# A change to a kernel

A Trainium2 kernel in raw Bass. Each change is traced through the code before it is run; then its result is given, and at the end why.

## The inputs

The reference program's inputs, by name, type and shape:

~~~text
x: float32 [4096, 128]
adj: float32 [4096, 4096]
L0_gnn_W: float32 [128, 128]
L0_gnn_b: float32 [128]
L1_gnn_W_msg: float32 [128, 128]
L1_gnn_b_msg: float32 [128]
L1_gnn_W_ih: float32 [384, 128]
L1_gnn_W_hh: float32 [384, 128]
L1_gnn_b_ih: float32 [384]
L1_gnn_b_hh: float32 [384]
L2_gnn_W_in: float32 [128, 128]
L2_gnn_W_out: float32 [128, 128]
L3_gnn_t: float32 [1]
L3_gnn_alpha: float32 [1]
L3_gnn_W: float32 [128, 128]
L3_gnn_b: float32 [128]
~~~

## The kernel

This version passes the check below. Parts that the changes do not touch are left out, as marked.

~~~python
import concourse.bass as bass
from concourse import mybir
from contextlib import ExitStack
import itertools
N = 4096
F = 128
P = 128
GC = 1024
NG = N // GC
GB = GC // P
NB = N // P
JB = 2
VU = GC // (JB * P)
NU = NB // JB
BANK = 512
CH = GC // BANK
CB = BANK // P
RAW = 7
HIGH = 6
PRODUCT_LAG = 6
EPS = 1e-5
L0, L1, L2, L2T, L3 = range(5)
LAYER = [0, 1, 2, 2, 3]
SWEEP_ORDER = ("0F 0F 0F 0S 0F 10 0S 0S 0S 0V 0S 0V 0D 1V 0V 0S 10 0D 0S 1S 0V 0V 0D 10 1S 0D 1S 10 20 1V 20 20 30 1S 30 1S 2S 1V 1S 20 1S 21 21 1V 21 2S 30 1V 30 2S 21 31 2V 31 2S 31 31 2V 2S 32 2V 3V 32 3S 32 3S 32 3S")
PARTS = ([(g, [k]) for g in range(2) for k in range(VU)] + [(2, [0, 1]), (2, [2, 3])] + [(3, [0, 1, 2, 3])])
SUMS_ON = {"S": "rows by act", "V": "rows by dve", "F": "rows by fold"}
HELD = VU
def first_summed(i):
    return i + ("%dF" % i in SWEEP_ORDER)
# ... lines 30 to 41 left out
        elif what in SUMS_ON:
# ... lines 43 to 46 left out
PASSES = [[(2, 2, [L0]), (3, 3, [L0]), (2, 3, [L0]), (1, 1, [L0]), (1, 3, [L0, L1]), (1, 2, [L0, L1]), (0, 3, [L0, L1]), (0, 2, [L0, L1]), (0, 1, [L0]), (0, 1, [L1])], [(2, 3, [L1]), (3, 2, [L1]), (0, 0, [L1]), (2, 1, [L1]), (1, 1, [L1]), (1, 0, [L1]), (2, 2, [L1]), (2, 0, [L1, L2]), (3, 0, [L1, L2]), (3, 3, [L1]), (3, 1, [L1, L2])], [(3, 1, [L2T]), (3, 0, [L2T]), (3, 2, [L2T]), (2, 0, [L2T]), (2, 1, [L2T]), (3, 3, [L2T]), (3, 2, [L2]), (3, 3, [L2]), (2, 3, [L2T]), (2, 2, [L2T]), (2, 2, [L2]), (2, 1, [L2]), (2, 3, [L2, L3]), (1, 2, [L2T]), (1, 1, [L2T]), (1, 2, [L2]), (1, 3, [L2T]), (1, 0, [L2T]), (1, 1, [L2]), (1, 2, [L3]), (1, 3, [L2]), (1, 3, [L3]), (1, 0, [L2]), (0, 3, [L2T]), (0, 0, [L2T]), (0, 1, [L2T]), (0, 2, [L2T]), (0, 1, [L2, L3]), (0, 2, [L2, L3]), (0, 3, [L2]), (0, 0, [L2]), (0, 3, [L3])], [(3, 3, [L3]), (3, 1, [L3]), (1, 1, [L3]), (1, 0, [L3]), (3, 2, [L3]), (3, 0, [L3]), (2, 2, [L3]), (0, 0, [L3]), (2, 1, [L3]), (2, 0, [L3])]]
def visits():
    out, seen = [], set()
    for g, j, products in itertools.chain(*PASSES):
        first = products != [L2T] and (g, j) not in seen
        if first:
            seen.add((g, j))
        out.append((g, j, products, "cols" if first else ""))
    return out
VISITS = visits()
SWEEP = len(sweep())
LOADS = sweep() + [(g, j, k, products, sums) for g, j, products, sums in VISITS for k in range(VU)]
UNITS = len(LOADS)
ALL = sorted((g, j, k) for g in range(NG) for j in range(NG) for k in range(VU))
for _p in (L0, L1, L2, L2T, L3):
    assert sorted((g, j, k) for g, j, k, ps, _ in LOADS if _p in ps) == ALL
for _kind in ("rows", "cols"):
    assert sorted((g, j, k) for g, j, k, _, sums in LOADS if sums.startswith(_kind)) == ALL
COLUMNS_DONE = 1 + max(unit for unit, load in enumerate(LOADS) if load[4] == "cols")
PART_OF = {(g, k): n for n, (g, ks) in enumerate(PARTS) for k in ks}
SUMMED = [[u for u in range(SWEEP) if LOADS[u][0] == g and LOADS[u][2] in ks and LOADS[u][4] in (SUMS_ON["S"], SUMS_ON["V"])]
          for g, ks in PARTS]
PART_END = [1 + max(us) for us in SUMMED]
FIRST_PART = [min(n for n, (g, _) in enumerate(PARTS) if g == i) for i in range(NG)]
LAST_PART = [max(n for n, (g, _) in enumerate(PARTS) if g == i) for i in range(NG)]
assert PART_END == sorted(PART_END)
SHARED = [[u for u in range(SWEEP) if LOADS[u][0] == g and LOADS[u][4] == "rows"] for g in range(NG)]
FOLDS = [[u for u in range(SWEEP) if LOADS[u][0] == g and LOADS[u][4] == SUMS_ON["F"]] for g in range(NG)]
SHARED_END = [1 + max(us, default=-1) for us in SHARED]
assert SHARED_END[1:] == sorted(SHARED_END[1:])
SUMS_ENDED = [{how: sum(load[4] == how for load in LOADS[:end]) for how in SUMS_ON.values()} for end in PART_END]
def slots():
    out, used, held_by = [], [-1] * (RAW + HELD), [-1] * HELD
    for unit, (g, j, k, products, sums) in enumerate(LOADS):
# ... lines 81 to 93 left out
SLOT = slots()
LOADED = [unit for unit in range(UNITS) if LOADS[unit][4] != "held"]
def landings(unit):
    return sum(SLOT[u] == SLOT[unit] for u in LOADED if u <= unit)
def last_use_before(unit):
    return max((u for u in range(unit) if SLOT[u] == SLOT[unit]), default=None)
def same_kind_before(unit):
    return sum(load[4] == LOADS[unit][4] for load in LOADS[:unit])
PASS_ENDS = [SWEEP + VU * sum(len(p) for p in PASSES[:n]) for n in range(len(PASSES) + 1)]
SAVED_AFTER = {(L1, 3, 2)}
class Run:
    def __init__(self, p, g, first):
        self.p, self.g, self.first, self.last = p, g, first, first
    @property
    def closed(self):
        return self.last + 1
def runs():
    out, open_run = [], {}
    for v, (g, j, k, products, _) in enumerate(LOADS):
# ... lines 113 to 126 left out
    before = [None, None]
# ... lines 128 to 134 left out
RUNS = runs()
HANDED_ON = {r.before: r for r in sorted(RUNS, key=lambda r: r.first)
             if r.before is not None and r.first == r.before.closed and r.before.last >= SWEEP}
OPENED_BY_CHUNK = {r.first for r in HANDED_ON.values()}
CLOSED_BY_CHUNK = {r.last for r in HANDED_ON} | {UNITS - 1}
LAST_RUN = max(RUNS, key=lambda r: r.last)
assert LAST_RUN.p == L3 and LOADS[UNITS - 1][3] == [L3] and UNITS - 1 not in OPENED_BY_CHUNK
HANDED_NO = {r: n for n, r in enumerate(sorted(HANDED_ON, key=lambda r: (r.last, HANDED_ON[r].p, r.p)) + [LAST_RUN])}
TURN_AT = {L1: 0, L3: 0}
PROJECT_AT = {L0: 2, L2: 3, L2T: 1, L3: 4}
SPLIT_WEIGHTS_AT = 19
SELF_LOW_AT = 3
MSG_LOW_AT = 3
MSG_AT = 1
GATES_AT = (3, 6)
MIX_AT = 9
TAKE_AT = 2
TAKE_LATER = {(L2, 1, False): -3, (L2T, 3, False): -1, (L3, 1, True): 1, (L1, 1, True): -1, (L0, 1, False): -1, (L3, 3, False): -3, (L3, 2, False): 2, (L0, 0, False): 1, (L2T, 1, False): 1, (L2, 3, False): 2, (L2, 0, False): -1, (L2, 0, True): 1, (L2T, 3, True): -1, (L3, 0, True): 2, (L3, 2, True): -1, (L2T, 2, True): 1, (L3, 3, True): -1, (L2T, 1, True): -1, (L1, 0, True): -1, (L1, 2, False): -2, (L3, 0, False): 1}
SCALE_AT = {L2: 6, L2T: 6, L3: 7}
HIGH_AT = {L0: 9, L1: 16, L2: 14}
ACT_NORM_AT = {L1: (16, 16), L2: (12, 13)}
ACT_MSG_AT = 3
ACT_GATES_AT = (6, 9)
ACT_NEW_AT = (7, 10)
OWN_AT = {L1: 0, L3: -5}
ADD_OWN_AT = (1, 2)
LAST_OWN_AT = (-4, -3, -1)
RESIDUAL_AT = {L0: 5, L1: 12, L2: 6, L2T: 6, L3: 7}
STATS_AT = {L0: (5, 5), L1: (12, 13), L2: (6, 6)}
NORM_AT = {L0: 7, L1: 14, L2: 9}
LOW_AT = {L0: 8, L1: 16, L2: 14}
DVE_NEW_AT = (6, 9)
DVE_MIX_AT = (7, 10)
DEGREES_AT = 25
ROW_STATS_AT = (1, 2, 2, -2)
ROW_COPY_AT = (18, 3, 2, 1)
ROW_SPREAD_AT = (0, 3, 2, 1)
ROW_BASE_AT = (3, 4, 4, 2)
PART_SUM_AT = [3, 1, 1, 0, 3, 1, 2, 0, 0, 0, 1]
PART_HIGH_AT = [0, 1, 2, 2, 5, 5, 2, 2, 2, 3, 3]
PART_LOW_AT = [2, 1, 2, 1, 1, 4, 2, 3, 3, 3, 3]
ROW_BASE = [max(PART_END[FIRST_PART[g]] - 1, SHARED_END[g] + ROW_BASE_AT[g]) for g in range(NG)]
PART_SUM = [max(PART_END[n] + PART_SUM_AT[n], ROW_BASE[g]) for n, (g, _) in enumerate(PARTS)]
for _at in ([0] * len(PARTS), PART_HIGH_AT, PART_LOW_AT):
    assert sorted(range(len(PARTS)), key=lambda n: (PART_SUM[n] + _at[n], n)) == list(range(len(PARTS)))
BIAS_AT = [SWEEP + at for at in (27, 27, 6, 12)]
# ... lines 181 to 183 left out
X_AFTER = (4, 1, 36, 38)
PARAMS_AFTER = 60
SPAN = {L0: 3, L1: 11, L2: 5, L2T: 1, L3: 1}
TAIL = 19
class Epilogue:
    def __init__(self, run, start):
        self.run, self.p, self.g, self.start = run, run.p, run.g, start
        run.epilogue = self
def epilogues():
    out, free = [], 0
    for r in sorted((r for r in RUNS if r.final), key=lambda r: (r.last, r.p)):
        out.append(Epilogue(r, max(r.closed, free)))
        free = out[-1].start + SPAN[r.p]
    return out
EPILOGUES = epilogues()
def shifts_before(k):
    return sum(NORM_OF[LAYER[e.p] + 1, e.g] < k for e in EPILOGUES if e.p in ACT_NORMED)
def before(e, products):
    return sum(x.p in products for x in EPILOGUES[:EPILOGUES.index(e)])
PROJ = (L0, L2, L2T, L3)
SELF = (L1, L3)
ACT_SCALED = (L2, L2T, L3)
ACT_NORMED = (L1, L2)
NORM = (L0, L1, L2)
NORM_OF = {}
# ... lines 209 to 211 left out
SPLIT_NO = {}
for _u in range(UNITS):
    if LOADS[_u][3]:
        SPLIT_NO[_u] = len(SPLIT_NO)
def splits_before(unit):
    return sum(u < unit for u in SPLIT_NO)
def takes(on_vector):
    out = {}
    for r in sorted(RUNS, key=lambda r: (take_unit(r), r.last, not r.final, r.p)):
        if r.has_partial == on_vector:
            out[r] = len(out)
    return out
def take_unit(r):
    start = r.epilogue.start if r.final and r.p != L1 else r.closed
    return start + TAKE_AT + TAKE_LATER.get((r.p, r.g, r.final), 0)
ACT_TAKES, DVE_TAKES = takes(False), takes(True)
W0, WMSG, WIH, WHH, WIN, WOUT, W3 = 0, 1, 2, 5, 8, 9, 10
NPAR = 11
WEIGHT = {L0: W0, L2: WIN, L2T: WOUT, L3: W3}
BR0, BR3 = 0, 1
BMSG, BIH, BHH = 0, 1, 4
NCOL = 7
def build_gnn(nc, x_in, a_rows, a_cols, params, rows, alpha, out):
    F32, F32R = mybir.dt.float32, mybir.dt.float32r
    ACT = mybir.ActivationFunctionType
    ALU = mybir.AluOpType
    AX = mybir.AxisListType
    ctx = ExitStack()
    with ctx:
        def sb(name, shape, dt=F32):
            return ctx.enter_context(nc.sbuf_tensor(name, shape, dt))
        def sem(name):
            return ctx.enter_context(nc.semaphore(name))
        with nc.sbuf_tensor("raw", [P, RAW, JB * GC], F32) as raw:
            pass
        a_low = sb("a_low", [P, RAW, JB * GC], F32R)
        a_high = sb("a_high", [P, HIGH, GC], F32R)
        x = sb("x", [P, NB, F])
        with nc.sbuf_tensor("held", [P, HELD, JB * GC], F32) as held:
            pass
        with nc.sbuf_tensor("held_low", [P, HELD, JB * GC], F32R) as held_low:
            pass
        h_high = [None, sb("h_high1", [P, NB, F], F32R)]
        h_low = [None, sb("h_low1", [P, NB, F], F32R)]
        h_high[0] = sb("h_high0", [P, NB, F], F32R)
        h_low[0] = sb("h_low0", [P, NB, F], F32R)
        partial = [sb(f"partial{i}", [P, GC]) for i in range(NG)]
        with nc.sbuf_tensor("par", [P, NPAR * P + NCOL], F32) as par:
# ... lines 260 to 265 left out
        with nc.sbuf_tensor("ybuf", [P, 2 * GC], F32) as ybuf:
# ... lines 267 to 306 left out
        acc = ctx.enter_context(nc.psum_tensor("acc", [P, 2, GC], F32))
        E = ctx.enter_context(nc.psum_tensor("E", [P, 4, BANK], F32))
        def landed_in(unit):
            slot = SLOT[unit]
            return raw[:, slot, :] if slot < RAW else held[:, slot - RAW, :]
        def low_in(unit):
            slot = SLOT[unit]
            return a_low[:, slot, :] if slot < RAW else held_low[:, slot - RAW, :]
        def bank(i):
            return E[:, i, :]
        def banks(i):
            return E[:, i:i + 2, :].rearrange("p a b -> p (a b)")
        def row_bank(g):
            return 2 * (g % 2)
        def row_sums(g):
            return bank(row_bank(g))[:, 0:GB]
        def part(n):
            g, ks = PARTS[n]
            return slice(g * GB + ks[0] * JB, g * GB + (ks[-1] + 1) * JB)
        def w(i):
            return par[:, bass.ts(i, P)]
        def gate_high(i):
            return gates_high[:, bass.ts(i - WIH, P)]
        def gate_low(i):
            return par_low[:, bass.ts(i, P)]
        def group(t, g):
            return t[:, g * GB:(g + 1) * GB, :]
        halves = [range(GB // 2), range(GB // 2, GB)]
        def pieces(e):
            if e.run is LAST_RUN:
                return [(True, range(0, CB)), (False, range(CB, GB))]
            return [(False, range(GB))]
        def blocks(flat):
            return flat.rearrange("p (b f) -> p b f", f=F)
        def partial_of(p, g):
            return partial[g - 2 if p == L2 else g]
# ... lines 343 to 348 left out
        act_half = sem("act_half")
        dve_half = sem("dve_half")
        pe_high = sem("pe_high")
        pe_half = sem("pe_half")
        first_chunk_closed = sem("first_chunk_closed")
        act_take = sem("act_take")
        dve_take = sem("dve_take")
        act_summed = sem("act_summed")
        dve_summed = sem("dve_summed")
# ... lines 358 to 393 left out
        msg_low_ready = sem("msg_low_ready")
        gate_weights = sem("gate_weights")
        projected = sem("projected")
        first_projected = sem("first_projected")
        scaled = sem("scaled")
        first_scaled = sem("first_scaled")
        biased = sem("biased")
        x_new = sem("x_new")
        first_x_new = sem("first_x_new")
        msg_done = sem("msg_done")
        msg_ready = sem("msg_ready")
        gates_done = sem("gates_done")
# ... lines 406 to 415 left out
        def wait(eng, semaphore, count):
            if count > 0:
                eng.wait_ge(semaphore, count)
        def sum_taken(eng, run, chunk=CH - 1):
            if run.has_partial:
                wait(eng, dve_take, CH * DVE_TAKES[run] + chunk + 1)
            else:
                wait(eng, act_take, CH * ACT_TAKES[run] + chunk + 1)
        def sum_closed(eng, run, chunk):
            if chunk == 0 and run in HANDED_NO:
                eng.wait_ge(first_chunk_closed, HANDED_NO[run] + 1)
            else:
                eng.wait_ge(pe_half, JB * splits_before(run.closed))
        def first_run(p, g):
            return next(r for r in RUNS if (r.p, r.g) == (p, g))
        def final_run(p, g):
            return next(r for r in RUNS if (r.p, r.g) == (p, g) and r.final)
        def partial_free(eng, r):
            if r.p == L1 and not r.has_partial:
                sum_taken(eng, final_run(L0, r.g))
            elif r.p == L2:
                wait(eng, msg_done, r.g - 2 + 1)
            elif r.p == L3 and r.g == 2:
                wait(eng, msg_done, 3)
            elif r.p == L3:
                sum_taken(eng, final_run(L2, 3 if r.g == 1 else 2))
        def workspace_free(eng, e):
            wait(eng, projected, before(e, PROJ))
            wait(eng, mix_turned, before(e, (L1,)))
        block = ctx.enter_context(nc.Block())
        @block.sync
        def _(sp):
            for n, unit in enumerate(LOADED):
# ... lines 449 to 456 left out
                if old is not None:
                    if LOADS[old][3]:
                        sp.wait_ge(pe_half, JB * (SPLIT_NO[old] + 1))
                    elif LOADS[old][4] == SUMS_ON["S"]:
                        sp.wait_ge(act_summed, same_kind_before(old) + 1)
                    else:
                        sp.wait_ge(dve_summed, same_kind_before(old) + 1)
                if SLOT[unit] >= RAW:
                    assert unit < SWEEP
                sp.dma_start(landed_in(unit), source).then_inc(landed[SLOT[unit]], 16)
                if n in X_AFTER:
                    i = X_AFTER.index(n)
                    sp.dma_start(group(x, i), group(x_in, i)).then_inc(x_loaded[i], 16)
                if n == PARAMS_AFTER:
                    sp.dma_start(par[:, :], params).then_inc(params_in, 16)
                    for r in range(2):
                        sp.dma_start(brow[:, r, :], rows[r:r + 1, :].partition_broadcast(P)).then_inc(rows_in, 16)
                    sp.dma_start(alpha_col[:, :], alpha.partition_broadcast(P)).then_inc(rows_in, 16)
            for e in EPILOGUES:
                if e.p == L3:
                    for first, blocks_of in pieces(e):
                        if first:
                            sp.wait_ge(first_x_new, 1)
                        else:
                            sp.wait_ge(x_new, before(e, PROJ) + 1)
                        mine = slice(e.g * GB + blocks_of.start, e.g * GB + blocks_of.stop)
                        sp.dma_start(out[:, mine, :], x[:, mine, :]).then_inc(stored, 16)
            sp.wait_ge(stored, 16 * sum(len(pieces(e)) for e in EPILOGUES if e.p == L3))
        @block.gpsimd
        def _(pool):
# ... lines 487 to 492 left out
            def reciprocal_std(k):
                pool.wait_ge(var_ready, k + 1)
                nc.gpsimd.tensor_tensor(rstd[:, :], veps[:, :], mhalf[:, 0:GB], ALU.pow).then_inc(rstd_ready, 1)
# ... lines 496 to 508 left out
        def _(act):
# ... lines 510 to 512 left out
            def normalize(k, g, half):
                act.wait_ge(shift_ready, shifts_before(k) + 1)
                act.wait_ge(part_done, len(PARTS))
                wait(act, h_ready, k)
                for b in halves[half]:
                    last = nc.scalar.activation(tn[:, bass.ts(b, F)], x[:, g * GB + b, :], ACT.Relu,
                                                scale=rstd[:, b:b + 1], bias=shift[:, b:b + 1])
                if half == 1:
                    last.then_inc(normed, 1)
            def high_part(k, layer, g):
                act.wait_ge(normed, k + 1)
                nc.scalar.activation(group(h_high[layer % 2], g), blocks(tn), ACT.Relu).then_inc(high_ready, 1)
# ... lines 525 to 537 left out
            def take(r):
# ... lines 539 to 544 left out
                for c in range(CH):
# ... lines 546 to 550 left out
                    else:
                        nc.scalar.copy(target[:, mine], acc[:, r.bank, mine]).then_inc(act_take, 1)
            def take_self(e):
                act.wait_ge(self_turned, before(e, SELF) + 1)
                workspace_free(act, e)
                wait(act, gates_done, CH * before(e, (L1,)))
                nc.scalar.copy(self_high[:, :], banks(2)).then_inc(selfT_high, 1)
                nc.scalar.copy(hsT, banks(2)).then_inc(selfT_ready, 1)
            def scale_projection(e):
                wait(act, x_new, before(e, PROJ))
                act.wait_ge(degrees_done, 2 if e.p == L2T else 1)
                for first, blocks_of in pieces(e):
                    if first:
                        act.wait_ge(first_projected, 1)
                    else:
                        act.wait_ge(projected, before(e, PROJ) + 1)
                    for b in blocks_of:
                        last = nc.scalar.activation(upd[:, bass.ts(b, F)], bank(b // CB)[:, bass.ts(b % CB, P)], ACT.Copy,
                                                    scale=scale[e.p][:, e.g * GB + b:e.g * GB + b + 1])
                    last.then_inc(first_scaled if first else scaled, 1)
            def message(e):
                act.wait_ge(msg_done, before(e, (L1,)) + 1)
                wait(act, projected, before(e, PROJ))
                wait(act, gates_done, CH * before(e, (L1,)))
                nc.scalar.activation(msg_high[:, :], banks(0), ACT.Relu, bias=cols[:, BMSG:BMSG + 1]).then_inc(msg_ready, 1)
                nc.scalar.activation(msgT, banks(0), ACT.Relu, bias=cols[:, BMSG:BMSG + 1]).then_inc(msg_ready, 1)
            def gates(q):
                act.wait_ge(gates_done, q + 1)
                wait(act, mixed, q)
                nc.scalar.activation(gate_r, bank(2), ACT.Sigmoid, bias=gbias[:, 0:1]).then_inc(r_ready, 1)
                nc.scalar.activation(gate_z, bank(3), ACT.Sigmoid, bias=gbias[:, 1:2]).then_inc(z_ready, 1)
            def new_state(q):
                act.wait_ge(new_sum, q + 1)
                nc.scalar.activation(new_n, new_n, ACT.Tanh, bias=cols[:, BIH + 2:BIH + 3]).then_inc(n_ready, 1)
            def epilogue(e, at):
                if at == TAKE_AT and e.p == L1:
                    take_self(e)
                if e.p in ACT_SCALED and at == SCALE_AT[e.p]:
                    scale_projection(e)
                if e.p == L1:
                    if at == ACT_MSG_AT:
                        message(e)
                    for c in range(CH):
                        q = CH * before(e, (L1,)) + c
                        if at == ACT_GATES_AT[c]:
                            gates(q)
                        if at == ACT_NEW_AT[c]:
                            new_state(q)
                if e.p in ACT_NORMED:
                    for half in range(2):
                        if at == ACT_NORM_AT[e.p][half]:
                            normalize(before(e, NORM), e.g, half)
                if e.p in NORM and at == HIGH_AT[e.p]:
                    high_part(before(e, NORM), LAYER[e.p] + 1, e.g)
# ... lines 605 to 640 left out
        def _(dve):
            done = [0]
            def step(ins):
                done[0] += 1
                ins.then_inc(small, 1)
                dve.wait_ge(small, done[0])
# ... lines 647 to 660 left out
            def normalize(k, g):
                dve.wait_ge(rstd_ready, k + 1)
                for b in range(GB):
                    last = nc.vector.tensor_scalar(tn[:, bass.ts(b, F)], x[:, g * GB + b, :], mv[:, b, 0:1],
                                                   rstd[:, b:b + 1], ALU.subtract, ALU.mult)
                last.then_inc(normed, 1)
            def mean_shift(k):
                dve.wait_ge(rstd_ready, k + 1)
                nc.vector.scalar_tensor_tensor(out=shift[:, :], in0=mv[:, :, 0], scalar=-1.0, in1=rstd[:, :],
                                               op0=ALU.mult, op1=ALU.mult).then_inc(shift_ready, 1)
            def low_part(k, layer, g):
                dve.wait_ge(high_ready, k + 1)
                nc.vector.scalar_tensor_tensor(out=group(h_low[layer % 2], g), in0=blocks(tn), scalar=0.0,
                                               in1=group(h_high[layer % 2], g).bitcast(F32),
                                               op0=ALU.max, op1=ALU.subtract).then_inc(h_ready, 1)
            def own(e):
                layer = LAYER[e.p] % 2
                dve.wait_ge(h_ready, NORM_OF[LAYER[e.p], e.g] + 1)
                wait(dve, self_turned, before(e, SELF))
                wait(dve, mixed, CH * before(e, (L1,)))
                if e.p == L3:
                    wait(dve, projected, before(e, (L0, L2, L2T)))
                nc.vector.tensor_tensor(blocks(hsT if e.p == L3 else upd), group(h_high[layer], e.g).bitcast(F32),
                                        group(h_low[layer], e.g).bitcast(F32), ALU.add).then_inc(own_ready, 1)
            def add_own(e):
                dve.wait_ge(self_turned, before(e, SELF) + 1)
                if e.run.has_partial:
                    sum_taken(dve, first_run(e.p, e.g))
                    target = partial_of(e.p, e.g)[:, :]
                else:
                    sum_taken(dve, e.run)
                    target = y
                nc.vector.scalar_tensor_tensor(out=target, in0=banks(2), scalar=one_m_a[:, 0:1], in1=target,
                                               op0=ALU.mult, op1=ALU.add).then_inc(self_added, 1)
            def take(r):
# ... lines 696 to 700 left out
                sum_taken(dve, first_run(r.p, r.g))
                if r.p == L3:
                    dve.wait_ge(self_added, before(r.epilogue, (L3,)) + 1)
                for c in range(CH):
                    sum_closed(dve, r, c)
                    mine = bass.ts(c, BANK)
                    if r.p == L3:
                        nc.vector.scalar_tensor_tensor(out=target[:, mine], in0=acc[:, r.bank, mine], scalar=alpha_col[:, 0:1],
                                                       in1=partial_of(r.p, r.g)[:, mine], op0=ALU.mult, op1=ALU.add)\
# ... lines 710 to 713 left out
            def degrees():
                dve.wait_ge(rows_in, 48)
                dve.wait_ge(params_in, 16)
                dve.wait_ge(rows_added, len(PARTS))
                a = alpha_col[:, 0:1]
                step(nc.vector.tensor_tensor(gbias[:, :], cols[:, BIH:BIH + 2], cols[:, BHH:BHH + 2], ALU.add))
# ... lines 720 to 728 left out
            def guarded_reciprocal(deg, sc):
                step(nc.vector.tensor_scalar(flag[:, 0, :], deg[:, :], 0.0, None, ALU.is_gt))
                step(nc.vector.tensor_scalar(flag[:, 1, :], flag[:, 0, :], -1.0, 1.0, ALU.mult, ALU.add))
                step(nc.vector.tensor_tensor(flag[:, 0, :], flag[:, 0, :], deg[:, :], ALU.mult))
                step(nc.vector.tensor_tensor(flag[:, 0, :], flag[:, 0, :], flag[:, 1, :], ALU.add))
                nc.vector.reciprocal(sc[:, :], flag[:, 0, :]).then_inc(degrees_done, 1)
            def split_weights():
                dve.wait_ge(gate_weights, 1)
                nc.vector.tensor_tensor(par_low[:, WIH * P:(WIH + 6) * P], par[:, WIH * P:(WIH + 6) * P],
                                        gates_high[:, :].bitcast(F32), ALU.subtract).then_inc(gate_weights, 1)
            def self_low_part(e):
                dve.wait_ge(selfT_high, before(e, (L1,)) + 1)
                dve.wait_ge(selfT_ready, before(e, (L1,)) + 1)
                wait(dve, gates_done, CH * before(e, (L1,)))
                nc.vector.tensor_tensor(self_low[:, :], hsT, self_high[:, :].bitcast(F32), ALU.subtract).then_inc(selfT_low, 1)
            def message_low_part(e):
                dve.wait_ge(msg_ready, 2 * before(e, (L1,)) + 2)
                nc.vector.tensor_tensor(msg_low, msgT, msg_high[:, :].bitcast(F32), ALU.subtract).then_inc(msg_low_ready, 1)
            def column_degrees():
                dve.wait_ge(act_half, JB * splits_before(COLUMNS_DONE))
                dve.wait_ge(degrees_done, 1)
                step(nc.vector.tensor_reduce(csum[:, :], cpart[:, :, :].rearrange("p g b -> p b g"), AX.X, ALU.add))
                guarded_reciprocal(csum, scale[L2T])
# ... lines 752 to 777 left out
            def part_steps(n, unit):
# ... lines 779 to 795 left out
                if unit == PART_SUM[n] + PART_LOW_AT[n]:
                    dve.wait_ge(part_high, n + 1)
                    nc.vector.scalar_tensor_tensor(
                        out=h_low[0][:, mine, :], in0=blocks(tn)[:, ks[0] * JB:(ks[-1] + 1) * JB, :], scalar=0.0,
                        in1=h_high[0][:, mine, :].bitcast(F32), op0=ALU.max, op1=ALU.subtract).then_inc(part_done, 1)
            def add_bias(g):
                dve.wait_ge(rows_in, 48)
                nc.vector.tensor_tensor(group(x, g), group(x, g),
                                        brow[:, BR0, :].unsqueeze(1).to_broadcast([P, GB, F]), ALU.add)\
                    .then_inc(bias_added, 1)
            def residual(e):
                v = before(e, PROJ)
                xg = group(x, e.g)
                if e.p == L0:
                    dve.wait_ge(projected, v + 1)
                elif e.run is not LAST_RUN:
                    dve.wait_ge(scaled, before(e, ACT_SCALED) + 1)
                if e.p == L0:
                    dve.wait_ge(bias_added, sum(at <= BIAS_AT[e.g] for at in BIAS_AT))
# ... lines 815 to 818 left out
                            scalar=scale[L0][:, e.g * GB + b:e.g * GB + b + 1], in1=xg[:, b, :],
                            op0=ALU.mult, op1=ALU.add)
                elif e.p == L3:
                    for n, (first, blocks_of) in enumerate(pieces(e)):
                        if first:
                            dve.wait_ge(first_scaled, 1)
                        else:
                            dve.wait_ge(scaled, before(e, ACT_SCALED) + 1)
                        mine = slice(blocks_of.start, blocks_of.stop)
                        nc.vector.tensor_tensor(blocks(upd)[:, mine, :], blocks(upd)[:, mine, :],
                                                brow[:, BR3, :].unsqueeze(1).to_broadcast([P, len(blocks_of), F]), ALU.add)\
                            .then_inc(biased, 1)
                        dve.wait_ge(biased, before(e, (L3,)) + n + 1)
                        last = nc.vector.scalar_tensor_tensor(out=xg[:, mine, :], in0=blocks(upd)[:, mine, :], scalar=0.0,
                                                              in1=xg[:, mine, :], op0=ALU.max, op1=ALU.add)
                        if first:
                            last.then_inc(first_x_new, 1)
                else:
                    last = nc.vector.tensor_tensor(xg, xg, blocks(upd), ALU.add)
                last.then_inc(x_new, 1)
                dve.wait_ge(x_new, v + 1)
            def new_state(q):
                dve.wait_ge(r_ready, q + 1)
                nc.vector.scalar_tensor_tensor(out=new_n, in0=bank(0), scalar=cols[:, BHH + 2:BHH + 3], in1=gate_r,
                                               op0=ALU.add, op1=ALU.mult).then_inc(reset_done, 1)
                dve.wait_ge(reset_done, q + 1)
                nc.vector.tensor_tensor(new_n, new_n, bank(1), ALU.add).then_inc(new_sum, 1)
            def mix(q, c):
                dve.wait_ge(n_ready, q + 1)
                nc.vector.tensor_tensor(gate_r, hsT[:, bass.ts(c, BANK)], new_n, ALU.subtract).then_inc(mixing, 1)
                dve.wait_ge(mixing, 2 * q + 1)
                nc.vector.tensor_tensor(gate_r, gate_r, gate_z, ALU.mult).then_inc(mixing, 1)
                dve.wait_ge(mixing, 2 * q + 2)
                nc.vector.tensor_tensor(hsT[:, bass.ts(c, BANK)], gate_r, new_n, ALU.add).then_inc(mixed, 1)
            def gru_residual(e):
                dve.wait_ge(mix_turned, before(e, (L1,)) + 1)
                nc.vector.tensor_tensor(group(x, e.g), group(x, e.g), blocks(banks(2)), ALU.add).then_inc(x_gru, 1)
            def epilogue(e, at):
                if e.p in SELF and at == (LAST_OWN_AT[0] if e.run is LAST_RUN else OWN_AT[e.p]):
                    own(e)
                if e.p == L3 and at == (LAST_OWN_AT[2] if e.run is LAST_RUN else ADD_OWN_AT[e.run.has_partial]):
                    add_own(e)
                if e.p in PROJ and at == RESIDUAL_AT[e.p]:
                    residual(e)
                if e.p == L1:
                    for c in range(CH):
                        q = CH * before(e, (L1,)) + c
                        if at == DVE_NEW_AT[c]:
                            new_state(q)
                        if at == DVE_MIX_AT[c]:
                            mix(q, c)
                    if at == SELF_LOW_AT:
                        self_low_part(e)
                    if at == MSG_LOW_AT:
                        message_low_part(e)
                    if at == RESIDUAL_AT[L1]:
                        gru_residual(e)
                if e.p in NORM:
                    k = before(e, NORM)
                    for half in range(2):
                        if at == STATS_AT[e.p][half]:
                            if e.p == L1:
                                dve.wait_ge(x_gru, before(e, (L1,)) + 1)
                            statistics(k, e.g, half)
                    if at == NORM_AT[e.p]:
                        if e.p in ACT_NORMED:
                            mean_shift(k)
                        else:
                            normalize(k, e.g)
                    if at == LOW_AT[e.p]:
                        low_part(k, LAYER[e.p] + 1, e.g)
# ... lines 890 to 936 left out
        def _(pe):
            pe.wait_ge(consts, 4)
            pe.wait_ge(rounded, 2)
            def fold_rows(g):
                pe.wait_ge(dve_folds, 2 * sum(len(f) for f in FOLDS[:g + 1]))
                for b in range(GB):
                    last = nc.tensor.matmul(row_sums(g)[:, b:b + 1], fold[:, bass.ts(b, P)], ones[:, 0:1],
                                            start=True, stop=True)
                last.then_inc(fold_summed, 1)
            def spread_rows(g):
                pe.wait_ge(row_copied, g)
                for b in range(GB):
                    last = nc.tensor.matmul(row_sums(g)[:, b:b + 1], rrow[:, bass.ts(b, P)], ones[0:1, 0:1],
                                            start=True, stop=True)
                last.then_inc(row_spread, 1)
            def turn_self(e):
                pe.wait_ge(rows_saved, NG)
                pe.wait_ge(own_ready, before(e, SELF) + 1)
                wait(pe, selfT_ready, before(e, (L1,)))
                wait(pe, self_added, before(e, (L3,)))
                wait(pe, z_ready, CH * before(e, (L1,)))
                wait(pe, x_gru, before(e, (L1,)))
                source = hsT if e.p == L3 else upd
                for b in range(GB):
                    last = nc.tensor.transpose(bank(2 + b // CB)[:, bass.ts(b % CB, P)], source[:, bass.ts(b, P)],
                                               ident[:, :])
                last.then_inc(self_turned, 1)
            def project(e):
                wait(pe, x_new, before(e, PROJ))
                wait(pe, new_sum, CH * before(e, (L1,)))
                pe.wait_ge(rows_saved, NG)
                if e.p == L3:
                    pe.wait_ge(self_added, before(e, (L3,)) + 1)
                for first, blocks_of in pieces(e):
                    sum_taken(pe, e.run, 0 if first else CH - 1)
                    source = hsT if e.p == L2 else y
                    for b in blocks_of:
                        last = nc.tensor.matmul(bank(b // CB)[:, bass.ts(b % CB, P)], source[:, bass.ts(b, P)],
                                                w(WEIGHT[e.p]), start=True, stop=True)
                    last.then_inc(first_projected if first else projected, 1)
            def message(e):
                sum_taken(pe, e.run)
                pe.wait_ge(x_new, before(e, PROJ))
                wait(pe, new_sum, CH * before(e, (L1,)))
                for c in range(CH):
                    last = nc.tensor.matmul(bank(c), w(WMSG), partial[e.g][:, bass.ts(c, BANK)], start=True, stop=True)
                last.then_inc(msg_done, 1)
            def gates(e, q, c):
                mine = bass.ts(c, BANK)
                n = before(e, (L1,))
                def three(target, i, high, low, start, stop):
                    nc.tensor.matmul(target, gate_high(i), high[:, mine], start=start, stop=False)
                    nc.tensor.matmul(target, gate_low(i), high[:, mine], start=False, stop=False)
                    return nc.tensor.matmul(target, gate_high(i), low[:, mine], start=False, stop=stop)
# ... lines 991 to 1003 left out
                three(bank(0), WHH + 2, self_high, self_low, True, True)
                three(bank(1), WIH + 2, msg_high, msg_low, True, True).then_inc(gates_done, 1)
            def turn_mix(e):
                pe.wait_ge(mixed, CH * (before(e, (L1,)) + 1))
                for b in range(GB):
                    last = nc.tensor.transpose(bank(2 + b // CB)[:, bass.ts(b % CB, P)], hsT[:, bass.ts(b, P)],
                                               ident[:, :])
                last.then_inc(mix_turned, 1)
            def epilogue(e, at):
                if e.p in SELF and at == (LAST_OWN_AT[1] if e.run is LAST_RUN else TURN_AT[e.p]):
                    turn_self(e)
                if e.p in PROJ and at == PROJECT_AT[e.p]:
                    project(e)
                if e.p == L1:
                    if at == MSG_AT:
                        message(e)
                    for c in range(CH):
                        if at == GATES_AT[c]:
                            gates(e, CH * before(e, (L1,)) + c, c)
                    if at == MIX_AT:
                        turn_mix(e)
            def high_by_chunk(unit, mine):
                g, j, k, _, _ = LOADS[unit]
                s = SPLIT_NO[unit]
                pe.wait_ge(act_half, JB * s + JB)
                for r in sorted(mine, key=lambda r: HANDED_NO.get(r.before, -1) if r.first == unit else -1):
                    for c in range(CH):
# ... lines 1031 to 1084 left out
            def low_by_half(unit, mine):
                g, j, k, _, sums = LOADS[unit]
                s = SPLIT_NO[unit]
                for jb in range(JB):
                    b = j * GB + k * JB + jb
                    pe.wait_ge(dve_half, JB * s + jb + 1)
                    if sums == "rows":
                        last_of_row = unit == SHARED[g][-1] and jb == JB - 1
# ... lines 1093 to 1100 left out
                                                    h_high[LAYER[r.p] % 2][:, b, :], low_in(unit)[:, jb * GC + c * BANK:jb * GC + (c + 1) * BANK],
                                                    start=False, stop=unit == r.last and jb == JB - 1)
                    last.then_inc(pe_half, 1)
            def multiply(unit):
                g, j, k, products, _ = LOADS[unit]
                mine = [r for r in RUNS if r.p in products and r.g == g and r.first <= unit <= r.last]
                for r in mine:
                    if r.p == L0 and (k == 0 or unit < SWEEP):
                        pe.wait_ge(part_done, (PART_OF[j, k] if unit < SWEEP else LAST_PART[j]) + 1)
                    elif r.p != L0 and k == 0:
                        pe.wait_ge(h_ready, NORM_OF[LAYER[r.p], j] + 1)
                    if unit == r.first and r.before is not None and r.before not in HANDED_NO:
                        sum_taken(pe, r.before)
                if unit in OPENED_BY_CHUNK:
                    high_by_chunk(unit, mine)
                else:
                    high_by_half(unit, mine)
                if unit in CLOSED_BY_CHUNK:
                    low_by_chunk(unit, mine)
                else:
                    low_by_half(unit, mine)
            for unit in range(UNITS + TAIL):
# ... lines 1123 to 1128 left out
                    pe.wait_ge(params_in, 16)
                for e in EPILOGUES:
                    epilogue(e, unit - e.start)
                if unit in SPLIT_NO:
                    multiply(unit)
def kernel(**inputs):
    import numpy as np
    import concourse.bacc as bacc
    from concourse.bass_utils import run_bass_kernel_spmd
    def tiles(a):
        return np.ascontiguousarray(
            a.reshape(NU, JB, P, NG, GC).transpose(3, 0, 2, 1, 4).reshape(NG * NU, P, JB * GC))
    a = {k: np.asarray(v) for k, v in inputs.items()}
    params = np.concatenate([
        a["L0_gnn_W"].T, a["L1_gnn_W_msg"].T, a["L1_gnn_W_ih"].T, a["L1_gnn_W_hh"].T, a["L2_gnn_W_in"],
        a["L2_gnn_W_out"], a["L3_gnn_W"].T, a["L1_gnn_b_msg"][:, None], a["L1_gnn_b_ih"].reshape(3, F).T,
        a["L1_gnn_b_hh"].reshape(3, F).T], axis=1)
    arrays = {
        "x_in": np.ascontiguousarray(a["x"].reshape(NB, P, F).transpose(1, 0, 2)), "a_rows": tiles(a["adj"].T), "a_cols": tiles(a["adj"]),
        "params": np.ascontiguousarray(params), "rows": np.stack([a["L0_gnn_b"], a["L3_gnn_b"]]),
        "alpha": a["L3_gnn_alpha"].reshape(1, 1),
    }
    nc = bacc.Bacc("TRN2", target_bir_lowering=False, num_devices=1, dynamic_dma_scratch_size=1024)
    f32 = mybir.dt.float32
    aps = {k: nc.dram_tensor(k, v.shape, f32, kind="ExternalInput").ap() for k, v in arrays.items()}
    out = nc.dram_tensor("out", (P, NB, F), f32, kind="ExternalOutput").ap()
    build_gnn(nc, out=out, **aps)
    r = run_bass_kernel_spmd(nc, [arrays], core_ids=[0])
    return np.ascontiguousarray(r.results[0]["out"].transpose(1, 0, 2)).reshape(N, F)
~~~

## The check

Each version is built for the chip and then run in the instruction-level simulator with its race detector on. The run must end, and the outputs must be finite and agree with the reference within bounds. A version can fail by a data race, a semaphore race, a deadlock, NaN or inf, wrong values, a read of memory that it has not written, or a refusal by the build. The simulator fills memory that was never written with NaN and refuses most reads of bytes that still belong to an earlier tile.

## Change 1, to the kernel above

~~~diff
--- before.py
+++ after.py
@@ -136,10 +136,11 @@
 HANDED_ON = {r.before: r for r in sorted(RUNS, key=lambda r: r.first)
              if r.before is not None and r.first == r.before.closed and r.before.last >= SWEEP}
 OPENED_BY_CHUNK = {r.first for r in HANDED_ON.values()}
-CLOSED_BY_CHUNK = {r.last for r in HANDED_ON} | {UNITS - 1}
+CLOSED_BY_CHUNK = {r.last for r in HANDED_ON}
 LAST_RUN = max(RUNS, key=lambda r: r.last)
-assert LAST_RUN.p == L3 and LOADS[UNITS - 1][3] == [L3] and UNITS - 1 not in OPENED_BY_CHUNK
-HANDED_NO = {r: n for n, r in enumerate(sorted(HANDED_ON, key=lambda r: (r.last, HANDED_ON[r].p, r.p)) + [LAST_RUN])}
+assert LAST_RUN.p == L3 and LOADS[UNITS - 1][3] == [L3]
+assert LAST_RUN.first < UNITS - 1 and UNITS - 1 not in OPENED_BY_CHUNK
+HANDED_NO = {r: n for n, r in enumerate(sorted(HANDED_ON, key=lambda r: (r.last, HANDED_ON[r].p, r.p)))}
 TURN_AT = {L1: 0, L3: 0}
 PROJECT_AT = {L0: 2, L2: 3, L2T: 1, L3: 4}
 SPLIT_WEIGHTS_AT = 19
@@ -332,10 +333,13 @@
         def group(t, g):
             return t[:, g * GB:(g + 1) * GB, :]
         halves = [range(GB // 2), range(GB // 2, GB)]
+        chunks = [range(c * CB, (c + 1) * CB) for c in range(CH)]
         def pieces(e):
             if e.run is LAST_RUN:
-                return [(True, range(0, CB)), (False, range(CB, GB))]
-            return [(False, range(GB))]
+                return [range(0, CB), range(CB, CB + CB // 2), range(CB + CB // 2, GB)]
+            return [range(GB)]
+        def banks_of(e):
+            return chunks if e.run is LAST_RUN else [range(GB)]
         def blocks(flat):
             return flat.rearrange("p (b f) -> p b f", f=F)
         def partial_of(p, g):
@@ -351,6 +355,7 @@
         pe_high = sem("pe_high")
         pe_half = sem("pe_half")
         first_chunk_closed = sem("first_chunk_closed")
+        last_closed = sem("last_closed")
         act_take = sem("act_take")
         dve_take = sem("dve_take")
         act_summed = sem("act_summed")
@@ -394,12 +399,9 @@
         msg_low_ready = sem("msg_low_ready")
         gate_weights = sem("gate_weights")
         projected = sem("projected")
-        first_projected = sem("first_projected")
         scaled = sem("scaled")
-        first_scaled = sem("first_scaled")
         biased = sem("biased")
         x_new = sem("x_new")
-        first_x_new = sem("first_x_new")
         msg_done = sem("msg_done")
         msg_ready = sem("msg_ready")
         gates_done = sem("gates_done")
@@ -474,11 +476,8 @@
                     sp.dma_start(alpha_col[:, :], alpha.partition_broadcast(P)).then_inc(rows_in, 16)
             for e in EPILOGUES:
                 if e.p == L3:
-                    for first, blocks_of in pieces(e):
-                        if first:
-                            sp.wait_ge(first_x_new, 1)
-                        else:
-                            sp.wait_ge(x_new, before(e, PROJ) + 1)
+                    for n, blocks_of in enumerate(pieces(e)):
+                        sp.wait_ge(x_new, before(e, PROJ) + n + 1)
                         mine = slice(e.g * GB + blocks_of.start, e.g * GB + blocks_of.stop)
                         sp.dma_start(out[:, mine, :], x[:, mine, :]).then_inc(stored, 16)
             sp.wait_ge(stored, 16 * sum(len(pieces(e)) for e in EPILOGUES if e.p == L3))
@@ -559,15 +558,12 @@
             def scale_projection(e):
                 wait(act, x_new, before(e, PROJ))
                 act.wait_ge(degrees_done, 2 if e.p == L2T else 1)
-                for first, blocks_of in pieces(e):
-                    if first:
-                        act.wait_ge(first_projected, 1)
-                    else:
-                        act.wait_ge(projected, before(e, PROJ) + 1)
+                for n, blocks_of in enumerate(pieces(e)):
+                    act.wait_ge(projected, before(e, PROJ) + (blocks_of.start // CB if e.run is LAST_RUN else 0) + 1)
                     for b in blocks_of:
                         last = nc.scalar.activation(upd[:, bass.ts(b, F)], bank(b // CB)[:, bass.ts(b % CB, P)], ACT.Copy,
                                                     scale=scale[e.p][:, e.g * GB + b:e.g * GB + b + 1])
-                    last.then_inc(first_scaled if first else scaled, 1)
+                    last.then_inc(scaled, 1)
             def message(e):
                 act.wait_ge(msg_done, before(e, (L1,)) + 1)
                 wait(act, projected, before(e, PROJ))
@@ -702,7 +698,10 @@
                 if r.p == L3:
                     dve.wait_ge(self_added, before(r.epilogue, (L3,)) + 1)
                 for c in range(CH):
-                    sum_closed(dve, r, c)
+                    if r is LAST_RUN:
+                        dve.wait_ge(last_closed, c + 1)
+                    else:
+                        sum_closed(dve, r, c)
                     mine = bass.ts(c, BANK)
                     if r.p == L3:
                         nc.vector.scalar_tensor_tensor(out=target[:, mine], in0=acc[:, r.bank, mine], scalar=alpha_col[:, 0:1],
@@ -819,11 +818,8 @@
                             scalar=scale[L0][:, e.g * GB + b:e.g * GB + b + 1], in1=xg[:, b, :],
                             op0=ALU.mult, op1=ALU.add)
                 elif e.p == L3:
-                    for n, (first, blocks_of) in enumerate(pieces(e)):
-                        if first:
-                            dve.wait_ge(first_scaled, 1)
-                        else:
-                            dve.wait_ge(scaled, before(e, ACT_SCALED) + 1)
+                    for n, blocks_of in enumerate(pieces(e)):
+                        dve.wait_ge(scaled, before(e, ACT_SCALED) + n + 1)
                         mine = slice(blocks_of.start, blocks_of.stop)
                         nc.vector.tensor_tensor(blocks(upd)[:, mine, :], blocks(upd)[:, mine, :],
                                                 brow[:, BR3, :].unsqueeze(1).to_broadcast([P, len(blocks_of), F]), ALU.add)\
@@ -831,12 +827,12 @@
                         dve.wait_ge(biased, before(e, (L3,)) + n + 1)
                         last = nc.vector.scalar_tensor_tensor(out=xg[:, mine, :], in0=blocks(upd)[:, mine, :], scalar=0.0,
                                                               in1=xg[:, mine, :], op0=ALU.max, op1=ALU.add)
-                        if first:
-                            last.then_inc(first_x_new, 1)
+                        if n + 1 < len(pieces(e)):
+                            last.then_inc(x_new, 1)
                 else:
                     last = nc.vector.tensor_tensor(xg, xg, blocks(upd), ALU.add)
                 last.then_inc(x_new, 1)
-                dve.wait_ge(x_new, v + 1)
+                dve.wait_ge(x_new, v + len(pieces(e)))
             def new_state(q):
                 dve.wait_ge(r_ready, q + 1)
                 nc.vector.scalar_tensor_tensor(out=new_n, in0=bank(0), scalar=cols[:, BHH + 2:BHH + 3], in1=gate_r,
@@ -961,19 +957,21 @@
                     last = nc.tensor.transpose(bank(2 + b // CB)[:, bass.ts(b % CB, P)], source[:, bass.ts(b, P)],
                                                ident[:, :])
                 last.then_inc(self_turned, 1)
-            def project(e):
+            def project(e, some):
                 wait(pe, x_new, before(e, PROJ))
                 wait(pe, new_sum, CH * before(e, (L1,)))
                 pe.wait_ge(rows_saved, NG)
                 if e.p == L3:
                     pe.wait_ge(self_added, before(e, (L3,)) + 1)
-                for first, blocks_of in pieces(e):
-                    sum_taken(pe, e.run, 0 if first else CH - 1)
+                for n, blocks_of in enumerate(banks_of(e)):
+                    if n not in some:
+                        continue
+                    sum_taken(pe, e.run, n if e.run is LAST_RUN else CH - 1)
                     source = hsT if e.p == L2 else y
                     for b in blocks_of:
                         last = nc.tensor.matmul(bank(b // CB)[:, bass.ts(b % CB, P)], source[:, bass.ts(b, P)],
                                                 w(WEIGHT[e.p]), start=True, stop=True)
-                    last.then_inc(first_projected if first else projected, 1)
+                    last.then_inc(projected, 1)
             def message(e):
                 sum_taken(pe, e.run)
                 pe.wait_ge(x_new, before(e, PROJ))
@@ -1013,7 +1011,7 @@
                 if e.p in SELF and at == (LAST_OWN_AT[1] if e.run is LAST_RUN else TURN_AT[e.p]):
                     turn_self(e)
                 if e.p in PROJ and at == PROJECT_AT[e.p]:
-                    project(e)
+                    project(e, (1,) if e.run is LAST_RUN else (0,))
                 if e.p == L1:
                     if at == MSG_AT:
                         message(e)
@@ -1101,6 +1099,26 @@
                                                     h_high[LAYER[r.p] % 2][:, b, :], low_in(unit)[:, jb * GC + c * BANK:jb * GC + (c + 1) * BANK],
                                                     start=False, stop=unit == r.last and jb == JB - 1)
                     last.then_inc(pe_half, 1)
+            def close_last():
+                r, unit = LAST_RUN, UNITS - 1
+                g, j, k, _, _ = LOADS[unit]
+                s = SPLIT_NO[unit]
+                high, low = h_high[LAYER[r.p] % 2], h_low[LAYER[r.p] % 2]
+                for c in range(CH):
+                    mine = bass.ts(c, BANK)
+                    pe.wait_ge(act_half, JB * s + JB)
+                    for jb in range(JB):
+                        for part in (high, low):
+                            nc.tensor.matmul(acc[:, r.bank, mine], part[:, j * GB + k * JB + jb, :],
+                                             a_high[:, (JB * s + jb) % HIGH, mine], start=False, stop=False)
+                    pe.wait_ge(dve_half, JB * s + JB)
+                    if c == CH - 1:
+                        project(r.epilogue, (0,))
+                    for jb in range(JB):
+                        last = nc.tensor.matmul(acc[:, r.bank, mine], high[:, j * GB + k * JB + jb, :],
+                                                low_in(unit)[:, jb * GC + c * BANK:jb * GC + (c + 1) * BANK],
+                                                start=False, stop=jb == JB - 1)
+                    last.then_inc(last_closed, 1)
             def multiply(unit):
                 g, j, k, products, _ = LOADS[unit]
                 mine = [r for r in RUNS if r.p in products and r.g == g and r.first <= unit <= r.last]
@@ -1129,7 +1147,9 @@
                     pe.wait_ge(params_in, 16)
                 for e in EPILOGUES:
                     epilogue(e, unit - e.start)
-                if unit in SPLIT_NO:
+                if unit == UNITS - 1:
+                    close_last()
+                elif unit in SPLIT_NO:
                     multiply(unit)
 def kernel(**inputs):
     import numpy as np
~~~

### Trace

1. Hunks in diff order.
   - Constants: UNITS-1 leaves `CLOSED_BY_CHUNK`, LAST_RUN leaves `HANDED_NO`, asserts change.
   - `pieces(e)`: for LAST_RUN, three block ranges 0-3, 4-5, 6-7. `banks_of(e)`: ranges 0-3, 4-7.
   - Semaphores: `last_closed` added; `first_projected`, `first_scaled`, `first_x_new` removed.
   - SP output loop: waits x_new with +n+1, DMAs each piece of x.
   - ACT `scale_projection`: waits projected, reads E banks 0/1, writes upd, increments scaled per piece.
   - DVE `take`: waits last_closed for LAST_RUN.
   - DVE `residual`: waits scaled per piece, increments x_new per piece.
   - PE `project(e, some)`: E banks 0/1 in chosen halves; the epilogue call passes (1,) for LAST_RUN.
   - PE `close_last`: new, replaces multiply at UNITS-1; acc, a_high, low_in, h_high, h_low.

2. Constants. VU = 1024/256 = 4, CH = 2, CB = 4, GB = 8. The last visits are (0,0), (2,1), (2,0), all [L3], so LAST_RUN is L3 with g=2, and UNITS-1 has j=0, k=3. Its run already holds visit (2,1), so first < UNITS-1 and the new assert holds. L3 g=2 has an earlier visit in the third pass, and TAKE_LATER holds a (L3, 2, False) entry, so the final run has a partial and is taken on the vector engine. LAST_RUN was numbered last in `HANDED_NO`, so the other numbers stay. Would any unit still look it up? `sum_closed` is bypassed by `if r is LAST_RUN`, and `HANDED_NO.get(r.before, -1)` concerns predecessors. None printed.

3. Epilogue times. L3 g=0 closes at UNITS-8, so its project is at UNITS-4 and its scale and residual at UNITS-1. LAST_RUN starts at UNITS: own at UNITS-4, turn_self at UNITS-3, add_own at UNITS-1, take at UNITS+2 (no (L3,2,True) entry), second project at UNITS+4, scale and residual at UNITS+7. TAIL 19 covers them.

4. What does `close_last` drop from multiply? The h_ready wait applies only at k == 0, and k is 3; unit UNITS-4 waited for j=0 on the same PE queue. The `r.before` wait applies only at r.first, which is earlier. The L0 wait does not apply. Only LAST_RUN is in `mine`, since the load's products are [L3].

5. Matmuls in `close_last`. For c=0, PE waits act_half JB*s+2, then issues four matmuls (jb 0,1; high, low) against `a_high[:, (JB*s+jb) % HIGH, 0:512]`. It waits dve_half JB*s+2, then issues two with `low_in`, stop on jb=1, increment last_closed to 1. c=1 repeats on columns 512:1024. That is the three-term product, six matmuls per chunk. All operands are F32R, with 128 stationary columns and 512 moving columns into one acc bank. start=False suits a run opened earlier. `for part in (high, low)` shadows the outer function `part` only inside this function. The bodies of high_by_half and low_by_half are partly left out, but the printed tail of low_by_half agrees in operands.

6. Do missing pe_half or pe_high increments starve anyone? pe_half for UNITS-1 would be waited by SP only for a later load in its slot, and none exists; `sum_closed` would need it only for a run closed at UNITS, which is LAST_RUN. Split code for ring reuse is left out, but no later unit reuses this one's buffers.

7. Could the embedded `project(r.epilogue, (0,))` deadlock? It sits before chunk 1's low matmuls and waits x_new for all earlier PROJ epilogues, new_sum, rows_saved, self_added before+1 and dve_take for chunk 0.
   - x_new: the last earlier one is g=0's residual, DVE unit UNITS-1, needing scaled from ACT at UNITS-1, which needs projected from PE at UNITS-4. All precede close_last on PE.
   - self_added: add_own at DVE UNITS-1 needs self_turned from PE at UNITS-3.
   - dve_take chunk 0: DVE take waits last_closed 1, incremented by PE before project, and does not need chunk 1. Its self_added wait is met by the same add_own.
   After chunk 0 DVE waits last_closed 2; PE passes project on chunk 0's increment and then supplies it. The loop is open. dve_half for the last unit was already needed before the old first chunk could close, so the split lies ahead of the take.

8. PSUM conflicts. While PE writes acc columns 512:1024, DVE reads 0:512 of the same r.bank row: 2 KiB apart, separate banks. project(0) writes E bank 0; ACT's last reading of it for g=0 is behind x_new. Later PE project(1) writes E bank 1 while ACT may read bank 0: different banks. The Trainium skill's PSUM page asks for ordering by bank and quadrant, which this gives. A `start=True` in E clears bits only over its own bank, so acc's open sum keeps its own.

9. Does PE read y before it is written? Blocks 0-3 span columns 0:511, equal to take chunk 0; `sum_taken(pe, e.run, 0)` waits CH*DVE_TAKES+1. Blocks 4-7 wait chunk 1 with +2. DVE writing y 512:1023 meanwhile touches other bytes. Take's opening lines, which guard y against g=0's project, are left out and unchanged.

10. projected counts. With v = before(e, PROJ), PE increments v+1 in close_last and v+2 at UNITS+4. ACT pieces: start 0 gives 0//4 = 0, wait v+1; start 4 gives v+2; start 6 gives 6//4 = 1, v+2. Both half-pieces read bank 1 after PE has finished it. Other epilogues have one range, n=0 in (0,), wait v+1. No epilogue follows LAST_RUN, so the extra increment disturbs no later total.

11. scaled, biased, x_new. ACT increments scaled three times; DVE waits before(e, ACT_SCALED)+1, +2, +3. biased waits 3+1, 3+2, 3+3, with one increment each. x_new gets one inside the loop at n=0 and n=1, and the third from the common `last.then_inc(x_new, 1)`; the final wait is v+3. For others the inner branch is false and the wait is v+1. SP waits v+1, v+2, v+3 and sends matching block ranges; the stored total is 16*(1+1+1+3) = 96. ACT writing upd blocks 4-5 beside DVE on 0-3 is disjoint. Each semaphore has one incrementing engine.

12. Removed semaphores: every printed wait on the three `first_*` names went with its increment.

13. Weighing. No fault is found. The riskiest new access is the early projection of blocks 0-3 inside the closing unit: its read of y closes on `sum_taken(pe, e.run, n if e.run is LAST_RUN else CH - 1)`, and its bank 0 write on `wait(pe, x_new, before(e, PROJ))`. Remaining doubt lies in left-out loop lines. The forecast is that the version passes.

Verdict before the run: it passes the check (chance of passing: 89 in 100).

### Result

The version passed the check. It also gave the right result on a Trainium2 chip.

## Why change 1 passed

A near version failed with a data race:

~~~text
PsumBankConflict: PSUM bank conflict (core 0): DVE READ(acc) and the earlier PE WRITE(acc) both use PSUM bank 1, partitions 0-31, and nothing orders them: the earlier instruction is PE instruction #4502 and engine DVE is only synchronized with PE instructions through #4500.
Prior Instruction I-11687 :  PE Matmult out=[dt.float32@acc_set+768:[[2048, 128], [1, 256]]] in=[dt.float32r@a_low_set+5888:[[14336, 128], [1, 256]], dt.float32r@h_high1_set+896:[[4096, 128], [1, 128]]] start_tensor_calc=False stop_tensor_calc=True tile_size=(128, 128) tile_position=(0, 0)  update:S[last_closed]++1
[cut]
~~~

From that version to this one (the hunks that bear on the fault; 2 others are left out):

~~~diff
--- before.py
+++ after.py
@@ -339,4 +339,6 @@
                 return [range(0, CB), range(CB, CB + CB // 2), range(CB + CB // 2, GB)]
             return [range(GB)]
+        def banks_of(e):
+            return chunks if e.run is LAST_RUN else [range(GB)]
         def blocks(flat):
             return flat.rearrange("p (b f) -> p b f", f=F)
@@ -558,5 +560,5 @@
                 act.wait_ge(degrees_done, 2 if e.p == L2T else 1)
                 for n, blocks_of in enumerate(pieces(e)):
-                    act.wait_ge(projected, before(e, PROJ) + n + 1)
+                    act.wait_ge(projected, before(e, PROJ) + (blocks_of.start // CB if e.run is LAST_RUN else 0) + 1)
                     for b in blocks_of:
                         last = nc.scalar.activation(upd[:, bass.ts(b, F)], bank(b // CB)[:, bass.ts(b % CB, P)], ACT.Copy,
@@ -696,10 +698,10 @@
                 if r.p == L3:
                     dve.wait_ge(self_added, before(r.epilogue, (L3,)) + 1)
-                for n, blocks_of in enumerate(pieces(r.epilogue) if r is LAST_RUN else chunks):
+                for c in range(CH):
                     if r is LAST_RUN:
-                        dve.wait_ge(last_closed, n + 1)
+                        dve.wait_ge(last_closed, c + 1)
                     else:
-                        sum_closed(dve, r, n)
-                    mine = slice(blocks_of.start * P, blocks_of.stop * P)
+                        sum_closed(dve, r, c)
+                    mine = bass.ts(c, BANK)
                     if r.p == L3:
                         nc.vector.scalar_tensor_tensor(out=target[:, mine], in0=acc[:, r.bank, mine], scalar=alpha_col[:, 0:1],
@@ -962,6 +964,6 @@
                 if e.p == L3:
                     pe.wait_ge(self_added, before(e, (L3,)) + 1)
-                for n, blocks_of in enumerate(pieces(e)):
-                    if some is not None and n not in some:
+                for n, blocks_of in enumerate(banks_of(e)):
+                    if n not in some:
                         continue
                     sum_taken(pe, e.run, n if e.run is LAST_RUN else CH - 1)
@@ -1099,26 +1101,23 @@
                     last.then_inc(pe_half, 1)
             def close_last():
-                r = LAST_RUN
+                r, unit = LAST_RUN, UNITS - 1
+                g, j, k, _, _ = LOADS[unit]
+                s = SPLIT_NO[unit]
+                high, low = h_high[LAYER[r.p] % 2], h_low[LAYER[r.p] % 2]
                 for c in range(CH):
-                    for unit in (UNITS - 1,):
-                        g, j, k, _, _ = LOADS[unit]
-                        s = SPLIT_NO[unit]
-                        pe.wait_ge(act_half, JB * s + JB)
-                        for jb in range(JB):
-                            for part in (h_high[LAYER[r.p] % 2], h_low[LAYER[r.p] % 2]):
-                                nc.tensor.matmul(acc[:, r.bank, bass.ts(c, BANK)], part[:, j * GB + k * JB + jb, :],
-                                                 a_high[:, (JB * s + jb) % HIGH, bass.ts(c, BANK)], start=False, stop=False)
-                        pe.wait_ge(dve_half, JB * s + JB)
-                        closes = unit == UNITS - 1
-                        if c == 1:
-                            project(r.epilogue, (0,))
-                        for mine in ([b for b in pieces(r.epilogue) if b.start // CB == c] if closes else [chunks[c]]):
-                            for jb in range(JB):
-                                last = nc.tensor.matmul(acc[:, r.bank, mine.start * P:mine.stop * P],
-                                                        h_high[LAYER[r.p] % 2][:, j * GB + k * JB + jb, :],
-                                                        low_in(unit)[:, jb * GC + mine.start * P:jb * GC + mine.stop * P],
-                                                        start=False, stop=mine.stop % CB == 0 and jb == JB - 1)
-                            if closes:
-                                last.then_inc(last_closed, 1)
+                    mine = bass.ts(c, BANK)
+                    pe.wait_ge(act_half, JB * s + JB)
+                    for jb in range(JB):
+                        for part in (high, low):
+                            nc.tensor.matmul(acc[:, r.bank, mine], part[:, j * GB + k * JB + jb, :],
+                                             a_high[:, (JB * s + jb) % HIGH, mine], start=False, stop=False)
+                    pe.wait_ge(dve_half, JB * s + JB)
+                    if c == CH - 1:
+                        project(r.epilogue, (0,))
+                    for jb in range(JB):
+                        last = nc.tensor.matmul(acc[:, r.bank, mine], high[:, j * GB + k * JB + jb, :],
+                                                low_in(unit)[:, jb * GC + c * BANK:jb * GC + (c + 1) * BANK],
+                                                start=False, stop=jb == JB - 1)
+                    last.then_inc(last_closed, 1)
             def multiply(unit):
                 g, j, k, products, _ = LOADS[unit]
~~~

The tightest place is the last sum's closing. DVE's `take` starts on `acc` while PE still closes the rest. The final group now leaves in three output pieces, but PSUM is handed over by whole banks: `mine = bass.ts(c, BANK)` with `dve.wait_ge(last_closed, c + 1)` in `take`, and one `last.then_inc(last_closed, 1)` per chunk in `close_last`. While DVE reads columns 0:512, PE writes 512:1024 in the next bank.

The near version looped over `pieces(r.epilogue)` in both places, so columns 512:768 and 768:1024 of one bank closed separately. The message shows a PE matmul with output `acc_set+768`, 256 columns, bank 1, incrementing `last_closed`: the third piece. DVE was ordered only through #4500, likely the second piece's closing matmul, so its read is likely that of 512:768; the message does not print the read's columns.

The rule is the skill's PSUM page's, and the message applies it: two engines in one bank and 32-partition quadrant need ordering even at disjoint columns.

The same split in E is avoided by `banks_of(e)` and `blocks_of.start // CB`. Before, ACT could read blocks 4-5 of bank 1 while PE projected blocks 6-7 into it (that pair not run).

The trace in hindsight. The forecast was right. Step 8 decided it for `acc`: a chunk is 512 fp32 columns, 2 KiB, one bank. Step 10 did the same for E: block starts 0, 4 and 6 give waits v+1, v+2 and v+2, so both half-pieces follow all of bank 1's matmuls.

Step 3 is false in one point: `TAKE_LATER` does hold `(L3, 2, True): -1`, so `take_unit` puts the last take at UNITS+1, not UNITS+2. It still comes after `add_own` at UNITS-1 and before the second project at UNITS+4, so the forecast does not rest on it.

Recounted: six matmuls per chunk, and 16*(1+1+1+3) = 96 for `stored`.

Step 2's run contents and partial, step 7's placing of the last unit's split, and step 9's guard on y lean on left-out lines. The run settles those doubts for this build: no deadlock, no race, right values, also on the chip.

To carry over. When a PSUM result is handed to another engine in smaller pieces, check that every wait still covers the whole bank the producer writes, even where the pieces' columns are disjoint; the finer pieces are safe downstream in SBUF here, where their fp32 bytes are disjoint and each has its own count.
